# A change to a kernel

A Trainium2 kernel in raw Bass. Each change is traced through the code before it is run; then its result is given, and at the end why.

## The inputs

The reference program's inputs, by name, type and shape:

~~~text
x: float32 [6250, 256]
src: int32 [106250]
dst: int32 [106250]
L0_gnn_W_root: float32 [256, 256]
L0_gnn_W_neigh: float32 [256, 256]
L0_gnn_b: float32 [256]
L0_ffn_router_w1: float32 [256, 128]
L0_ffn_router_b1: float32 [128]
L0_ffn_router_w2: float32 [128, 6]
L0_ffn_router_b2: float32 [6]
L0_ffn_expert_w1: float32 [6, 256, 256]
L0_ffn_expert_b1: float32 [6, 256]
L0_ffn_expert_w2: float32 [6, 256, 256]
L0_ffn_expert_b2: float32 [6, 256]
L0_ffn_expert_w3: float32 [6, 256, 256]
L0_ffn_expert_b3: float32 [6, 256]
~~~

## The kernel

This version passes the check below. Parts that the changes do not touch are left out, as marked.

~~~python
from contextlib import ExitStack
import concourse.bass as bass
from concourse import mybir
F32 = mybir.dt.float32
F16 = mybir.dt.float16
I32 = mybir.dt.int32
I16 = mybir.dt.int16
U32 = mybir.dt.uint32
ALU = mybir.AluOpType
ACT = mybir.ActivationFunctionType
AX_X = mybir.AxisListType.X
P = 128
EPS = 1e-5
SQUARES = 6
HOTS = 6
BANKS = 4
LAG = 3
OFFS = 8
TOP_PAD = 8
GROUP = 4
ALL_ONE = dict(allow_small_or_imprecise_dtypes=True)
class Count:
    def __init__(self):
        self.n = 0
    def up(self, by=1):
        self.n += by
        return self.n
def gnn_moe_kernel(nc, x, src, dst, w_root, w_neigh, b_gnn, rw1, rb1, rw2, rb2,
                   ew1, eb1, ew2, eb2, ew3, eb3, out):
    N, D = x.shape
    E = src.shape[0]
    NE, _, HID = ew1.shape
    RH = rw1.shape[1]
    KD = D // P
    KH = HID // P
    NB = -(-N // P)
    LAST = N - (NB - 1) * P
    FULL, TAIL = divmod(E, P)
    T = FULL + (TAIL > 0)
    C = 8
    TC = -(-T // C)
    TW = C * TC
    R8 = 8
    RT = P // R8
    GG = -(-((TC * P + 2 * NB * (R8 - 1)) // R8) // P)
    HI = GG * R8
    NT = ((E + NB * (R8 - 1)) // R8 + NB * (RT - 1)) // RT
    NTR = -(-NT // R8) * R8
    SPARE_ROW = NTR * RT
    TJ = -(-NT // P)
    W1 = D + 2
    W2 = 2 * D
    CODE = 256
    HALF = 1024
    SLOTS = 24
    BT = 13
    MR = 14
    BY_POOL = (0, 3)
    FIRST = 12
    DIGIT = 64
    ROWS_T = TC + 2
    BY_ACT = 10
    CH = 7
    NCH = -(-NB // CH)
    HD = 3
    HR, XS = 2, 3
    YB, YG, XR = 4, 6, 4
    SPREAD = 150
    AHEAD = 6
    with ExitStack() as ctx:
        def sb(name, shape, dt=F32):
            return ctx.enter_context(nc.sbuf_tensor(name, shape, dt))
        def sem(name):
            return ctx.enter_context(nc.semaphore(name))
        def flat(a):
            return a.rearrange("p c b -> p (c b)")
        xn_table = nc.dram_tensor("xn_table", [NB * P, D], F32, kind="Internal").ap()
        h_table = nc.dram_tensor("h_table", [NB * P, D], F32, kind="Internal").ap()
        edge_list = nc.dram_tensor("edge_list", [SPARE_ROW + C * GG * P, R8], F32, kind="Internal").ap()
        block_of = nc.dram_tensor("block_of", [1, P * TJ], I32, kind="Internal").ap()
        node = sb("node", [P, NB, D])
# ... lines 82 to 95 left out
        def take(n):
            nonlocal taken
            taken += n
            assert taken <= NB * D
            return free[:, taken - n:taken]
# ... lines 101 to 112 left out
        earlier = take(TC // 2).bitcast(F16)
# ... lines 114 to 116 left out
        def take_cb(n=NB):
            return take(C * n).rearrange("p (c b) -> p c b", c=C)
        nrow, cum, row0, before, move, whole_rows = (take_cb() for _ in range(6))
# ... lines 120 to 122 left out
        hot = graph[:, 0:HOTS * P].rearrange("p (r m) -> p r m", m=P)
        idx = graph[:, HOTS * P:HOTS * P + NT].bitcast(U32)
        local = graph[:, HOTS * P + NT:HOTS * P + NT + NTR]
        offs = graph[0:1, HOTS * P + NT + NTR:HOTS * P + NT + NTR + P * TJ].bitcast(I32)
        iota = sb("iota", [P, P])
        ident = sb("ident", [P, P])
        below = sb("below", [P, P])
        ones = sb("ones", [P, P])
# ... lines 131 to 145 left out
        wg = late[:, 0:2 * KD * D].rearrange("p (k n) -> p k n", n=D)
        tmp = late[:, 2 * KD * D:4 * KD * D].rearrange("p (a n) -> p a n", a=2)
        lhs = late[:, 4 * KD * D:6 * KD * D].rearrange("p (a n) -> p a n", a=2)
        bg = late[0:1, 6 * KD * D:6 * KD * D + D]
# ... lines 150 to 155 left out
        ps = [ctx.enter_context(nc.psum_tensor(f"ps{i}", [P, 512], F32)) for i in range(8)]
        at = 0
        def carve_sort(n):
            nonlocal at
            at += n
            return big[:, at - n:at]
# ... lines 162 to 184 left out
        NG = len(groups)
        cut = [0, 4, 7, 10, NG]
        chunks = [range(groups[i][0], groups[j - 1][-1] + 1) for i, j in zip(cut, cut[1:])]
        NS = len(chunks)
        tiles_in = [(2 * P * len(c) + NE * (P - 1)) // P for c in chunks]
        tile0 = [sum(tiles_in[:s]) for s in range(NS + 1)]
        XT = tile0[-1]
        CB, CT = max(len(c) for c in chunks), max(tiles_in)
        assert CT <= P
        W12 = KD * HID + KH * HID + 2 * KH
        REC = W12 + KH * D + D
# ... lines 196 to 218 left out
        NBR = 2 * NE * KH + 1
# ... lines 220 to 246 left out
        WR = 3
# ... lines 248 to 261 left out
        y_table = [nc.dram_tensor(f"y_table{s}", [c * P, D], F32, kind="Internal").ap() for s, c in enumerate(tiles_in)]
# ... lines 263 to 314 left out
        s_one = sem("ones_set")
        s_row = [sem(f"row_in_{i}") for i in range(SLOTS)]
        s_hot = [sem(f"edge_hot_made_{i}") for i in (1, 2)]
        s_sum = [sem(f"tile_summed_{i}") for i in (1, 2)]
# ... lines 319 to 322 left out
        s_rP = sem("root_product")
        s_rA = sem("root_kept")
# ... lines 325 to 380 left out
        N_EDGE_DMA = 2 + 2 * (TAIL > 0)
        slot_i, low3, lane_i = bucket_i, other_i, bucket_f.bitcast(I32)
        def across(a, t0, n, m):
            return a[:, t0:t0 + n, :].unsqueeze(2).to_broadcast([P, n, m // 2, 2])
        def counted(n, m):
            return iota_h[:, 0:m].rearrange("p (m q) -> p m q", q=2).unsqueeze(1).to_broadcast([P, n, m // 2, 2])
        def paired(a):
            return a.rearrange("p t (m q) -> p t m q", q=2)
        def sp_edges(e):
            for t, a, n in ((src_i, src, 1), (dst_i, dst, 2)):
                e.dma_start(t[:, 0:FULL], a[0:P * FULL].rearrange("(p t) -> p t", p=P)).then_inc(s_edges, 16)
                if TAIL:
                    e.wait_ge(s_pads, n)
                    e.dma_start(t[0:TAIL, FULL:T], a[P * FULL:E].rearrange("(p t) -> p t", t=1)).then_inc(s_edges, 16)
            e.dma_start(wg[:, 0:KD, :], w_root.rearrange("(k p) n -> p k n", p=P)).then_inc(s_wg, 16)
            e.dma_start(wg[:, KD:2 * KD, :], w_neigh.rearrange("(k p) n -> p k n", p=P)).then_inc(s_wg, 16)
            e.dma_start(bg[:, :], b_gnn.rearrange("(a n) -> a n", a=1)).then_inc(s_wg, 16)
            e.wait_ge(s_const, 5)
            e.dma_start(edge_list[0:SPARE_ROW, :].rearrange("(p k) a -> p (k a)", p=P),
                        local[:, :]).then_inc(s_zeroed, 16)
            for n, (a, z) in enumerate(((0, FIRST), (FIRST, NB))):
                e.wait_ge(s_digit, 2)
                for h in range(2):
                    e.dma_start(hot_t[TC + h:TC + h + 1, a:z, :], digits[a:z, h, :]).then_inc(s_based[n], 16)
            e.wait_ge(s_xpad, 1)
            e.dma_start(node[:, 0:NB - 1, :], x[0:(NB - 1) * P, :].rearrange("(b p) d -> p b d", p=P)).then_inc(s_x, 16)
            e.dma_start(node[0:LAST, NB - 1, :], x[(NB - 1) * P:N, :]).then_inc(s_x, 16)
            e.wait_ge(s_seg, 1)
            e.dma_start(block_of.rearrange("a (p j) -> p (a j)", p=P), seg_i[:, :]).then_inc(s_offs, 16)
            e.wait_ge(s_offs, 16)
            e.dma_start(offs[:, :], block_of).then_inc(s_offs, 16)
        def pool_edges(e):
            e.iota(iota[:, :], [[1, P]], base=0, channel_multiplier=0, **ALL_ONE).then_inc(s_const, 1)
            e.iota(seg_k[:, :], [[1, TJ]], base=0, channel_multiplier=TJ, **ALL_ONE).then_inc(s_const, 1)
            e.iota(rownum[:, :], [[P, GG]], base=0, channel_multiplier=1, **ALL_ONE).then_inc(s_const, 1)
            e.memset(ones[:, :], 1.0).then_inc(s_const, 1)
            e.memset(local[:, :], 0.0).then_inc(s_const, 1)
            e.memset(ident[:, :], 0.0).then_inc(s_const, 1)
            e.iota(far[:, :], [[CODE, NT - T]], base=0, channel_multiplier=CODE * ((N - NT + T) // P),
# ... lines 420 to 429 left out
            for h, weight in ((0, float(DIGIT)), (1, 1.0)):
                e.wait_ge(s_earlier, 2 + h)
                e.affine_select(out=earlier[0:ROWS_T, :], in_=earlier[0:ROWS_T, :], compare_op=ALU.not_equal,
                                fill=weight, base=-(TC + h), pattern=[[0, TC]],
                                channel_multiplier=1).then_inc(s_earlier, 1)
            e.iota(minus, [[-1, NB]], base=0, channel_multiplier=0, **ALL_ONE).then_inc(s_minus_b, 1)
            e.wait_ge(s_bucket, 3)
            for b in range(NB):
# ... lines 438 to 458 left out
        def pe_edges(e):
# ... lines 460 to 472 left out
            e.wait_ge(s_nrow, 2)
            e.matmul(ps[4][0:NB, 0:C], below[0:NB, 0:NB], small_t[0:NB, 3, :], start=True, stop=True).then_inc(s_row0, 1)
            e.matmul(ps[5][:, 0:C * NB], ones[0:NB, :], flat(nrow_wide)[0:NB, :], start=True, stop=True).then_inc(s_row0, 1)
            e.wait_ge(s_earlier, 4)
            for b in range(NB):
# ... lines 478 to 506 left out
        def act_edges(e):
            for i in range(2):
                e.wait_ge(s_bkt_t, i + 1)
                e.activation(bucket_t[0:TC, i * 512:(i + 1) * 512], ps[i][0:TC, :], ACT.Copy).then_inc(s_bkt_c, 1)
            e.wait_ge(s_minus_b, 1)
            e.wait_ge(s_bucket, 3)
            made = 0
            for b in range(NB):
                if b % 5 not in BY_POOL:
# ... lines 516 to 520 left out
                    if b >= MR:
                        e.wait_ge(s_pick, 2 * (b - MR + 1))
                    e.activation(mask[b % MR], aside[made % 2], ACT.Relu, bias=ones[:, 0:1], scale=-1.0).then_inc(s_maska, 1)
            e.wait_ge(s_code, 1)
            for k in range(TW // BT):
# ... lines 526 to 536 left out
        def act_low(e, c):
            e.wait_ge(s_sorted, (c + 1) * TC // BT)
            if c >= 2:
                e.wait_ge(s_list, c - 1)
            e.activation(lowpart[:, c % 2, :], ps[4 + c % 2][:, HI:2 * HI], ACT.Copy).then_inc(s_lowp, 1)
        def dve_edges(e):
            e.memset(src_i[:, FULL:TW], NB * P).then_inc(s_pads, 1)
            e.memset(dst_i[:, FULL:TW], 0).then_inc(s_pads, 1)
            e.wait_ge(s_const, 1)
            e.tensor_copy(iota_h, iota[:, :]).then_inc(s_wide, 1)
            e.wait_ge(s_edges, 16 * N_EDGE_DMA)
            e.tensor_scalar(bucket_i, src_i, 7, None, ALU.logical_shift_right).then_inc(s_bucket, 1)
# ... lines 549 to 590 left out
            e.tensor_tensor(nrow_wide[0:NB, :, :], ident[0:NB, 0:NB].unsqueeze(1).to_broadcast([NB, C, NB]),
                            fill_t.unsqueeze(2).to_broadcast([NB, C, NB]), ALU.mult).then_inc(s_nrow, 1)
            e.wait_ge(s_v, v.up())
            e.tensor_scalar(need_i, need_i, 3, None, ALU.logical_shift_right).then_inc(s_v, 1)
# ... lines 595 to 604 left out
            e.tensor_tensor(base_i[0:NB, :].rearrange("p (c n) -> p c n", c=C),
                            base_t[0:NB, :].rearrange("p (c n) -> p c n", c=C),
                            off_t.unsqueeze(2).to_broadcast([NB, C, P]), ALU.add).then_inc(s_v, 1)
            e.wait_ge(s_v, v.up())
            e.tensor_scalar(digit_i[0][0:NB, :], base_i[0:NB, :], 6, None, ALU.logical_shift_right).then_inc(s_v, 1)
# ... lines 610 to 632 left out
            e.wait_ge(s_v, v.up())
            e.tensor_copy(high, bucket_i.unsqueeze(2).to_broadcast([P, TW, 2])).then_inc(s_v, 1)
            e.wait_ge(s_v, v.up())
            e.tensor_scalar(bucket_i, dst_i, 3, 8, ALU.bitwise_and, ALU.logical_shift_left).then_inc(s_v, 1)
# ... lines 637 to 646 left out
            e.wait_ge(s_v, v.n)
            e.tensor_copy(low, low_h.unsqueeze(2).to_broadcast([P, TW, 2])).then_inc(s_v, 1)
            v.up()
            for b in range(NB):
# ... lines 651 to 668 left out
            e.wait_ge(s_v, v.up())
            e.tensor_copy(lane_of, lane_i.unsqueeze(2).to_broadcast([P, TW, 2])).then_inc(s_v, 1)
            e.tensor_tensor(col_of, slot_i.unsqueeze(2).to_broadcast([P, TW, 2]),
                            low3.unsqueeze(2).to_broadcast([P, TW, 2]), ALU.add).then_inc(s_v, 1)
            e.wait_ge(s_v, v.up(2))
            e.memset(before[:, 0, :], 0.0).then_inc(s_v, 1)
# ... lines 675 to 691 left out
            e.wait_ge(s_v, v.up())
            e.tensor_tensor(move, before, start_f.unsqueeze(1).to_broadcast([P, C, NB]), ALU.add).then_inc(s_v, 1)
            e.wait_ge(s_v, v.up())
            e.tensor_tensor(move, move, row0, ALU.subtract).then_inc(s_v, 1)
# ... lines 696 to 707 left out
            e.tensor_copy(code_f, high[:, :, 0]).then_inc(s_code, 1)
            e.memset(node[:, NB - 1, :], 0.0).then_inc(s_xpad, 1)
            e.wait_ge(s_wide, 1)
            for k in range(TW // BT):
# ... lines 712 to 723 left out
                for i, part, u in ((0, high, BY_ACT), (1, low, 0)):
                    e.tensor_tensor(paired(hot_col[:, r, u:BT, i, :]), paired(is_col[:, r, u:BT, :]),
                                    across(part, k * BT + u, BT - u, HI), ALU.mult).then_inc(s_hcold, 1)
                if t == 1 and c:
                    dve_list(e, c - 1)
                if t == 3:
                    dve_rows(e, c)
            dve_list(e, C - 1)
            e.tensor_tensor(seen, end_f.unsqueeze(1).to_broadcast([P, TJ, NB]),
                            seg_k[:, :].unsqueeze(2).to_broadcast([P, TJ, NB]), ALU.is_le).then_inc(s_v, 1)
            e.wait_ge(s_v, v.up())
            e.tensor_reduce(seg[:, :], seen, AX_X, ALU.add).then_inc(s_v, 1)
            e.wait_ge(s_v, v.up())
            e.tensor_scalar(seg[:, :], seg[:, :], float(NB - 1), None, ALU.min).then_inc(s_v, 1)
            e.wait_ge(s_v, v.up())
            e.tensor_scalar(seg_i[:, :], seg[:, :], float(W2), None, ALU.mult).then_inc(s_seg, 1)
        def dve_list(e, c):
            e.wait_ge(s_lowp, c + 1)
            e.scalar_tensor_tensor(lists[:, c, :], ps[4 + c % 2][:, 0:HI], float(HALF), lowpart[:, c % 2, :],
                                   ALU.mult, ALU.add).then_inc(s_list, 1)
        def dve_rows(e, c):
            shape = [P, GG, NB + 1]
            a = passed[c % 2]
            if c == 0:
                e.wait_ge(s_const, 3)
            e.tensor_tensor(a, row_at[:, c, :].unsqueeze(1).to_broadcast(shape),
                            rownum[:, :].unsqueeze(2).to_broadcast(shape), ALU.is_le).then_inc(s_v, 1)
            e.wait_ge(s_v, v.up())
            e.tensor_tensor(a, a, jump[:, c, :].unsqueeze(1).to_broadcast(shape), ALU.mult).then_inc(s_v, 1)
            e.wait_ge(s_v, v.up())
            e.tensor_reduce(dest_f[:, c, :], a, AX_X, ALU.add).then_inc(s_v, 1)
            e.wait_ge(s_v, v.up())
            e.tensor_tensor(dest[:, c, :], dest_f[:, c, :], rownum[:, :], ALU.add).then_inc(s_dest, 1)
        def sp_nodes(e):
            e.wait_ge(s_scat, 16 * C * GG)
            e.wait_ge(s_dest, C)
            e.dma_start(loaded_tiles[:, 0:whole, :],
                        tiles_of[0:whole * P, :].rearrange("(j p) q -> p j q", p=P)).then_inc(s_lists, 16)
            if rest:
                e.dma_start(loaded_tiles[0:rest, whole, :], tiles_of[whole * P:NT, :]).then_inc(s_lists, 16)
            for i in XN_ORDER:
                b0, b1 = i * CH, min(NB, i * CH + CH)
                e.wait_ge(*xn_made(b1 - 1))
                e.dma_start(xn_table[b0 * P:b1 * P, :].rearrange("(b p) d -> p b d", p=P),
                            node[:, b0:b1, :]).then_inc(s_xnout, 16)
        BY_SCALE = (1, 4)
        XN_ORDER = (0, 1, 2, 3, 4, 5, 6)
        assert NCH == len(XN_ORDER)
        def xn_made(b):
            if b // CH in BY_SCALE:
                return s_xna, sum(1 for a in range(b + 1) if a // CH in BY_SCALE)
            return s_xn, sum(1 for a in range(b + 1) if a // CH not in BY_SCALE)
        def act_nodes(e):
            e.wait_ge(s_var, 1)
            e.activation(nsc[:, 1, :], nsc[:, 0, :], ACT.Sqrt).then_inc(s_root, 1)
            e.wait_ge(s_minus, 1)
            for b in range(NB):
                if b // CH in BY_SCALE:
                    e.activation(node[:, b, :], node[:, b, :], ACT.Identity, bias=nsc[:, 2, b:b + 1],
                                 scale=rstd[:, b:b + 1]).then_inc(s_xna, 1)
        def dve_rsqrt(e, b0, n):
            var, root, quot = (nsc[:, i, b0:b0 + n] for i in range(3))
            e.reciprocal(quot, root).then_inc(s_v, 1)
            e.wait_ge(s_v, v.up())
            e.tensor_tensor(quot, quot, var, ALU.mult).then_inc(s_v, 1)
            e.wait_ge(s_v, v.up())
            e.tensor_tensor(root, root, quot, ALU.add).then_inc(s_v, 1)
            e.wait_ge(s_v, v.up())
            e.tensor_scalar(root, root, 0.5, None, ALU.mult).then_inc(s_v, 1)
            e.wait_ge(s_v, v.up())
            e.reciprocal(rstd[:, b0:b0 + n], root).then_inc(s_v, 1)
            e.wait_ge(s_v, v.up())
        def dve_nodes(e):
            e.wait_ge(s_x, 32)
            for b in range(NB):
                e.bn_stats(stats[:, b, :], node[:, b, :]).then_inc(s_v, 1)
            e.wait_ge(s_v, v.up(NB))
            for b in range(NB):
# ... lines 802 to 807 left out
            for b in range(NB):
                if b // CH not in BY_SCALE:
                    e.tensor_scalar(node[:, b, :], node[:, b, :], mv[:, b, 0:1], rstd[:, b:b + 1], ALU.subtract,
                                    ALU.mult).then_inc(s_xn, 1)
            e.wait_ge(s_listT, 1)
            e.wait_ge(s_sorted, TW // BT)
            for i in range(-(-TJ // per)):
                a, z = i * 512, min(NT, (i + 1) * 512)
                e.tensor_copy(ci[:, a:z], ps[i][:, 0:z - a]).then_inc(s_v, 1)
                v.up()
# ... lines 818 to 827 left out
            e.wait_ge(s_v, v.up())
            e.tensor_scalar(local[:, 0:NT], cl, -1.0, None, ALU.add).then_inc(s_v, 1)
            e.wait_ge(s_idx, 1)
            e.wait_ge(s_v, v.up())
# ... lines 832 to 836 left out
        STRIDE = NT // (NB + 2)
        def beside(k):
            return k // STRIDE if k % STRIDE == 0 and k // STRIDE <= NB else None
        def rows_in(k, i):
            if i == 0:
                return 16 * (k // SLOTS + 1)
            ring = SLOTS - SQUARES
            return 16 * (len(range(k % ring, NT, SLOTS)) + k // ring + 1)
        def pool_pass(e, i):
            table, ring = ((xn_table, SLOTS), (h_table, SLOTS - SQUARES))[i]
            if i == 0:
                e.wait_ge(s_idx, 1)
                e.wait_ge(s_xnout, 16 * NCH)
                e.wait_ge(s_one, 1)
            else:
                e.wait_ge(s_hout, 16 * NCH)
                e.wait_ge(s_mP, NB)
            for k in range(NT):
                slot = k % ring
                if k >= ring:
                    e.wait_ge(s_sum[i], k - ring + 1)
                row = rows2[:, slot, :] if i else rows1[:, slot, 0:D]
                e.indirect_dma_start(out=row, out_offset=None, in_=table,
                                     in_offset=bass.IndirectOffsetOnAxis(ap=idx[:, k:k + 1], axis=0)
                                     ).then_inc(s_row[slot], 16)
                if i and k == AHEAD:
                    e.wait_ge(s_mclr, NB)
                    e.iota(lane_no, [[0, 1]], base=0, channel_multiplier=1, **ALL_ONE).then_inc(s_pad, 1)
                    e.memset(logits, -1e30).then_inc(s_pad, 1)
        def act_pass(e, i):
            for k in range(NT):
                if i:
                    ring = SLOTS - SQUARES
                    slot, sq = k % ring, ring + k % SQUARES
                    e.wait_ge(s_row[slot], rows_in(k, 1))
                    if k >= SQUARES:
                        e.wait_ge(s_sum[1], k - SQUARES + 1)
                    e.activation(rows2[:, sq, :], rows2[:, slot, :], ACT.Square).then_inc(s_sq, 1)
                    if k == SPREAD:
                        act_spread(e)
                elif beside(k) is not None:
                    act_root(e, beside(k))
        def pe_pass(e, i):
            ring, width = ((SLOTS, W1), (SLOTS - SQUARES, W2))[i]
            for k in range(NT):
                slot, sq = k % ring, ring + k % SQUARES
                moving, out_ = rows1[:, slot, :], ps[k % BANKS][:, 0:width]
                e.wait_ge(s_row[slot], rows_in(k, i))
                e.wait_ge(s_hot[i], k + 1)
                if i:
                    moving = rows2[:, slot:sq + 1:sq - slot, :]
                    out_ = out_.rearrange("p (a w) -> p a w", a=2)
                    e.wait_ge(s_sq, k + 1)
                if k >= BANKS:
                    e.wait_ge(s_add[i], k - BANKS + 1)
                e.matmul(out_, hot[:, k % HOTS, :], moving, start=True, stop=True).then_inc(s_sum[i], 1)
                if i and k == SPREAD:
                    pe_spread(e)
                if i == 0 and beside(k) is not None:
                    pe_root(e, beside(k))
        def dve_places(a):
            z = min(NT, a + OFFS)
            _, places = nc.values_load_multi_w_load_instructions(
                offs[0:1, a:z], engines=[mybir.EngineType.DVE], min_val=0, max_val=(NB - 1) * W2,
                skip_runtime_bounds_check_because="the block's number was limited to NB - 1")
            return dict(zip(range(a, z), places))
        def dve_pass(e, i):
            width = (W1, W2)[i]
            if i:
                e.wait_ge(s_h, NB)
                e.wait_ge(s_mclr, NB)
            else:
                e.wait_ge(s_offs, 32)
            place = dve_places(0)
            for k in range(NT + LAG):
                a = k - LAG
                if a >= 0 and a % OFFS == 0 and a + OFFS < NT:
                    place.update(dve_places(a + OFFS))
                if k < NT:
                    if k >= HOTS:
                        e.wait_ge(s_sum[i], k - HOTS + 1)
                    e.tensor_scalar(hot[:, k % HOTS, :], iota[:, :], local[:, k:k + 1], None,
                                    ALU.is_equal).then_inc(s_hot[i], 1)
                if a >= 0:
                    e.wait_ge(s_sum[i], a + 1)
                    if a:
                        e.wait_ge(s_add[i], a)
                    block = acc[:, bass.ds(place.pop(a), width)]
                    e.tensor_tensor(block, ps[a % BANKS][:, 0:width], block, ALU.add).then_inc(s_add[i], 1)
        def pe_root(e, b):
            if b < NB:
                e.wait_ge(*xn_made(b))
                if b >= 2:
                    e.wait_ge(s_rL, b - 1)
                for j in range(KD):
                    m = e.transpose(ps[4 + b % 2][:, j * P:(j + 1) * P], node[:, b, j * P:(j + 1) * P], ident[:, :])
                m.then_inc(s_rT, 1)
            if b:
                a = b - 1
                e.wait_ge(s_rL, a + 1)
                if a == 0:
                    e.wait_ge(s_wg, 48)
                if a >= 2:
                    e.wait_ge(s_rA, a - 1)
                for j in range(KD):
                    e.matmul(ps[6 + a % 2][:, 0:D], lhs[:, a % 2, j * P:(j + 1) * P], wg[:, j, :], start=(j == 0),
                             stop=False)
                e.matmul(ps[6 + a % 2][:, 0:D], ones[0:1, :], bg[:, :], start=False, stop=True).then_inc(s_rP, 1)
        def act_root(e, b):
            if b < NB:
                e.wait_ge(s_rT, b + 1)
                if b >= 2:
                    e.wait_ge(s_rP, b - 1)
                e.activation(lhs[:, b % 2, 0:D], ps[4 + b % 2][:, 0:D], ACT.Copy).then_inc(s_rL, 1)
            if b:
                a = b - 1
                e.wait_ge(s_rP, a + 1)
                if a == 0:
                    e.wait_ge(s_xnout, 16 * NCH)
                e.activation(node[:, a, :], ps[6 + a % 2][:, 0:D], ACT.Copy).then_inc(s_rA, 1)
        def dve_h(e):
            e.wait_ge(s_add[0], NT)
            e.tensor_copy(deg[:, :], by_block[:, :, D]).then_inc(s_deg, 1)
            e.wait_ge(s_deg, 1)
            e.tensor_scalar(rden[:, :], deg[:, :], 1.0, None, ALU.max).then_inc(s_v, 1)
            e.wait_ge(s_v, v.up())
            e.reciprocal(rden[:, :], rden[:, :]).then_inc(s_v, 1)
            e.tensor_scalar(deg[:, :], deg[:, :], -0.5, None, ALU.mult).then_inc(s_deg, 1)
            e.wait_ge(s_v, v.up())
            for b in range(-1, NB):
                if b + 1 < NB:
                    a = b + 1
                    if a >= HD:
                        e.wait_ge(s_mT, a - HD + 1)
                    e.tensor_scalar(mean[:, a % HD, :], by_block[:, a, 0:D], rden[:, a:a + 1], None,
                                    ALU.mult).then_inc(s_mean, 1)
                if b >= 1:
                    dve_pre(e, b - 1)
            dve_pre(e, NB - 1)
        def dve_pre(e, b):
            e.wait_ge(s_mP, b + 1)
            if b == 0:
                e.wait_ge(s_rA, NB)
            if b >= HD:
                e.wait_ge(s_h, b - HD + 1)
            e.tensor_tensor(pre[:, b % HD, :], ps[HD + b % HD][:, 0:D], node[:, b, :], ALU.add).then_inc(s_pre, 1)
        def pool_h(e):
            e.wait_ge(s_deg, 2)
            for b in range(NB):
                e.memset(by_block[:, b, D:W2], 0.0)
                e.wait_ge(s_h, b + 1)
                e.tensor_scalar(by_block[:, b, 0:D], node[:, b, :], deg[:, b:b + 1], None, ALU.mult).then_inc(s_mclr, 1)
        def pe_h(e):
            for b in range(NB + 1):
                if b < NB:
                    e.wait_ge(s_mean, b + 1)
                    if b >= HD:
                        e.wait_ge(s_mL, b - HD + 1)
                    elif b == 0:
                        e.wait_ge(s_add[0], NT)
                    for j in range(KD):
                        m = e.transpose(ps[b % HD][:, j * P:(j + 1) * P], mean[:, b % HD, j * P:(j + 1) * P],
                                        ident[:, :])
                    m.then_inc(s_mT, 1)
                if b:
                    a = b - 1
                    e.wait_ge(s_mL, a + 1)
                    if a >= HD:
                        e.wait_ge(s_pre, a - HD + 1)
                    for j in range(KD):
                        m = e.matmul(ps[HD + a % HD][:, 0:D], left[:, a % HD, j * P:(j + 1) * P], wg[:, KD + j, :],
                                     start=(j == 0), stop=(j == KD - 1))
                    m.then_inc(s_mP, 1)
        def act_h(e):
            for b in range(NB + 1):
                if b < NB:
                    e.wait_ge(s_mT, b + 1)
                    if b >= HD:
                        e.wait_ge(s_mP, b - HD + 1)
                    e.activation(left[:, b % HD, :], ps[b % HD][:, 0:D], ACT.Copy).then_inc(s_mL, 1)
                if b:
                    a = b - 1
                    e.wait_ge(s_pre, a + 1)
                    e.activation(node[:, a, :], pre[:, a % HD, :], ACT.Relu).then_inc(s_h, 1)
        def sp_h(e):
            for i in range(NCH):
                b0, b1 = i * CH, min(NB, i * CH + CH)
                e.wait_ge(s_h, b1)
                e.dma_start(h_table[b0 * P:b1 * P, :].rearrange("(b p) d -> p b d", p=P),
                            node[:, b0:b1, :]).then_inc(s_hout, 16)
        SORT = ((0,), (1,), (2,), (3, "sums"), (4,), (5,), (6,), (7,), (8,), (9, "places"), (10,), (11, "places"), (12,))
        SORT_SLOWLY = ((0,), (1, 2), (3,), ("sums",), (4,), (5,), (6,), (7,), (8,), (9,), ("places",), (10,), (11,),
                       ("places", 12))
        plan, span_of, span_no = [], {}, {}
        def half_of(g):
            return range(-(-len(groups[g]) // 2))
        def pair_of(g, h):
            return groups[g][2 * h:2 * h + 2]
        def side_work():
            ticks = {}
            def put(t, *stage):
                ticks.setdefault(t, []).append(stage)
            def x1_of(pair, t):
                for j, g in enumerate(pair):
                    put(t + j, "x1", g)
                    for h in half_of(g):
                        put(t + j, "tanh", g, h)
                    put(t + 3 + j, "x2", g)
                return t + 3 + len(pair)
# ... lines 1046 to 1058 left out
            def x1_slowly(pair, t):
                for g in pair:
                    put(t, "x1", g)
                    for h in half_of(g):
                        t += 1
                        put(t, "tanh", g, h)
                    put(t + 2, "x2", g)
                return t + 3
# ... lines 1067 to 1081 left out
            def sort_of(s, t, ticks_of):
                halves = iter(range(2))
                for i, steps in enumerate(ticks_of):
                    for step in steps:
                        if step == "sums":
                            put(t + i, "sums", s)
                        elif step == "places":
                            put(t + i, "places", s, next(halves))
                        else:
                            put(t + i, "sort", s, step)
                return t + len(ticks_of)
            pairs = [[list(range(g, min(g + 2, z))) for g in range(a, z, 2)] for a, z in zip(cut, cut[1:])]
            for i, pair in enumerate(pairs[0]):
                x1_of(pair, 2 * i)
# ... lines 1096 to 1108 left out
        def plan_last_stages():
# ... lines 1110 to 1120 left out
            for k in range(XT):
# ... lines 1122 to 1135 left out
                if s:
                    space = (tiles_in[s] - 4) / len(chunks[s - 1])
                    for i, b in enumerate(chunks[s - 1]):
                        if k - tile0[s] == 4 + int(i * space):
                            plan.append(("bring", b))
                        if k - tile0[s] == min(4 + int(i * space) + 2, tiles_in[s] - 1):
                            plan.append(("back", b))
            for i, b in enumerate(chunks[-1]):
# ... lines 1144 to 1149 left out
        N_EW = 16 * (1 + 3 * NE)
        y_pairs = [list(range(k, min(k + 2, z))) for a, z in zip(tile0, tile0[1:]) for k in range(a, z, 2)]
        pair_no = {k: q for q, pair in enumerate(y_pairs) for k in pair}
        def y_written(q):
            return s_yout[q % (YB // 2)], 16 * (q // (YB // 2) + 1)
        def sp_records(e):
# ... lines 1156 to 1166 left out
            for i in range(NE):
                for at_, a in ((0, ew1), (KD * HID, ew2), (W12, ew3)):
                    e.dma_start(records[:, i, at_:at_ + KH * D].rearrange("p (k n) -> p k n", k=KH),
                                a[i].rearrange("(k p) n -> p k n", p=P)).then_inc(s_ew, 16)
# ... lines 1171 to 1173 left out
        def sp_h_again(e, g):
            b0, n = groups[g][0], len(groups[g])
            if g >= HR:
                e.wait_ge(s_u, g - HR + 1)
            e.dma_start(h_again[:, g % HR, 0:n, :],
                        h_table[b0 * P:(b0 + n) * P, :].rearrange("(b p) d -> p b d", p=P)).then_inc(s_hin[g % HR], 16)
        def sp_x_again(e, g):
            b0, n = groups[g][0], len(groups[g])
            e.wait_ge(s_vv, g + 1)
            if g >= XS:
                e.wait_ge(s_x1, g - XS + 1)
            if g < NG - 1:
                e.dma_start(xn[:, b0:b0 + n, :],
                            x[b0 * P:(b0 + n) * P, :].rearrange("(b p) d -> p b d", p=P)).then_inc(s_xin[g % XS], 16)
            else:
                e.wait_ge(s_vv, NG + 1)
                e.dma_start(xn[0:LAST, b0, :], x[b0 * P:N, :]).then_inc(s_xin[g % XS], 16)
        def sp_last(e):
            for stage, n, *step in plan:
                if stage == "x1":
                    sp_x_again(e, n)
                    if n + HR < NG:
                        sp_h_again(e, n + HR)
                elif stage == "flip" and step[0] == half_of(n)[-1]:
                    b0, m = groups[n][0], len(groups[n])
                    e.wait_ge(s_xn2, b0 + m)
# ... lines 1200 to 1209 left out
        def sp_store(e, b):
            b0 = groups[b // GROUP][0]
            full = b + 1 if b < NB - 1 else b
            e.wait_ge(s_acc, 2 * (b + 1))
            if full > b0:
                e.dma_start(out[b0 * P:full * P, :].rearrange("(b p) d -> p b d", p=P),
                            x1[:, b0:full, :]).then_inc(s_out, 16)
            if b == NB - 1:
                e.dma_start(out[b * P:N, :], x1[0:LAST, b, :]).then_inc(s_out, 16)
        def sp_end(e):
            e.wait_ge(s_out, 16 * (sum(1 for g in groups if min(g[-1] + 1, NB - 1) > g[0]) + 1))
            e.wait_ge(s_hout, 16 * NCH)
            e.wait_ge(s_xnout, 16 * NCH)
            e.wait_ge(s_offs, 32)
            e.wait_ge(s_zeroed, 16)
            e.wait_ge(s_scat, 16 * C * GG)
            for i in range(2):
                e.wait_ge(s_xnout2[i], 16 * len(range(i, NG, 2)))
            for q in range(len(y_pairs) - YB // 2, len(y_pairs)):
                e.wait_ge(*y_written(q))
        def pool_last(e):
            for stage, n, *step in plan:
                if stage == "fetch":
                    pool_fetch(e, n)
                elif stage == "bring":
                    pool_bring(e, n)
        def pool_fetch(e, k):
            s = chunk_of[k]
            last = chunks[s][-1] // GROUP
            e.wait_ge(s_srt, s + 1)
            for g in (last - 1, last):
                e.wait_ge(s_xnout2[g % 2], 16 * (g // 2 + 1))
            if k >= XR:
                e.wait_ge(s_turn, k - XR + 1)
            e.indirect_dma_start(out=xg[:, k % XR, :], out_offset=None, in_=xn_table,
                                 in_offset=bass.IndirectOffsetOnAxis(ap=tok[:, k:k + 1], axis=0)
                                 ).then_inc(s_xg[k % XR], 16)
        def pool_bring(e, b):
            s = [b in c for c in chunks].index(True)
            for c in range(2):
                i = 2 * b + c
                for q in range(pair_no[tile0[s + 1] - 1] - YB // 2 + 1, pair_no[tile0[s + 1] - 1] + 1):
                    e.wait_ge(*y_written(q))
                if i >= YG:
                    e.wait_ge(s_acc, i - YG + 1)
                e.indirect_dma_start(out=y_in[:, i % YG, :], out_offset=None, in_=y_table[s],
                                     in_offset=bass.IndirectOffsetOnAxis(ap=y_row[:, c, b:b + 1], axis=0)
                                     ).then_inc(s_back[i % YG], 16)
# ... lines 1258 to 1297 left out
        def dve_variation(e, g):
            b0, n = groups[g][0], len(groups[g])
            s_part, q_part = (by_block[:, b0:b0 + n, i * D:(i + 1) * D] for i in range(2))
            e.wait_ge(s_hin[g % HR], 16 * (g // HR + 1))
            e.tensor_tensor(s_part, s_part, h_again[:, g % HR, 0:n, :], ALU.mult).then_inc(s_u, 1)
            e.wait_ge(s_u, g + 1)
            e.scalar_tensor_tensor(s_part, s_part, -2.0, q_part, ALU.mult, ALU.add).then_inc(s_vv, 1)
            if g == NG - 1:
                e.wait_ge(s_vv, NG)
                e.memset(q_part, 0.0).then_inc(s_vv, 1)
        def dve_x1(e, g):
            b0, n = groups[g][0], len(groups[g])
            e.wait_ge(s_tanh, b0 + n)
            e.wait_ge(s_xin[g % XS], 16 * (g // XS + 1))
            e.tensor_tensor(x1[:, b0:b0 + n, :], x1[:, b0:b0 + n, :], xn[:, b0:b0 + n, :], ALU.add).then_inc(s_x1, 1)
            e.wait_ge(s_x1, g + 1)
            for b in groups[g]:
                e.bn_stats(stats[:, b, :], x1[:, b, :]).then_inc(s_stat, 1)
        def dve_route(e, g, step):
# ... lines 1317 to 1329 left out
            if step == 5:
# ... lines 1331 to 1335 left out
                e.tensor_tensor(logits[:, b0:b0 + n, 0:NE],
                                ps[6][:, 0:n * TOP_PAD].rearrange("p (i m) -> p i m", m=TOP_PAD)[:, :, 0:NE],
                                wide_b2.unsqueeze(1).to_broadcast([P, n, NE]), ALU.add).then_inc(s_lga, 1)
        def dve_sort(e, s, step):
            blocks, nt = chunks[s], tiles_in[s]
# ... lines 1341 to 1366 left out
            elif step == 2:
                e.wait_ge(s_v, v.n)
                e.tensor_tensor(pk, lg, top[:, 0:n, 0:1].to_broadcast(shape), ALU.subtract).then_inc(s_so, 1)
                e.tensor_tensor(s_d, top[:, 0:n, 1], top[:, 0:n, 0], ALU.subtract).then_inc(s_so, 1)
            elif step == 3:
# ... lines 1372 to 1419 left out
            elif step == 6:
                e.tensor_tensor(plc, cum_, tot, ALU.subtract).then_inc(s_v, 1)
                e.wait_ge(s_v, v.up())
                e.tensor_tensor(plc, plc, off.unsqueeze(2).to_broadcast(by_expert), ALU.add).then_inc(s_v, 1)
                e.wait_ge(s_v, v.up())
                e.tensor_tensor(place[:, 0:NE * n], place[:, 0:NE * n], ps[7][:, 0:NE * n], ALU.add).then_inc(s_v, 1)
# ... lines 1426 to 1452 left out
            elif step in (8, 10):
# ... lines 1454 to 1456 left out
                e.tensor_tensor(th[:, 1, :, :], iota[:, 0:nt].unsqueeze(1).to_broadcast(wide),
                                tile_f[:, c, 0:n].unsqueeze(2).to_broadcast(wide), ALU.is_equal).then_inc(s_v, 1)
                e.wait_ge(s_v, v.up())
                if s == 0 and c == 0:
# ... lines 1461 to 1477 left out
        def act_last(e):
            for stage, n, *step in plan:
# ... lines 1480 to 1488 left out
                elif stage == "flip":
# ... lines 1490 to 1494 left out
                    e.activation(xnT[n % 2][:, j:j + m, :, :].rearrange("p b k m -> p (b k m)"), ps[4][:, 0:m * D],
                                 ACT.Copy).then_inc(s_xnM, 1)
                elif stage == "route":
                    act_route(e, n, step[0])
# ... lines 1499 to 1508 left out
                elif stage == "turn":
                    e.wait_ge(s_turn, n + 1)
                    if n >= 2:
                        e.wait_ge(s_l1, n - 1)
                    e.activation(xT[:, n % 2, :], ps[0][:, 0:D], ACT.Copy).then_inc(s_moved, 1)
                elif stage == "layer1":
                    e.wait_ge(s_l1, n + 1)
# ... lines 1516 to 1532 left out
        def act_spread(e):
            e.wait_ge(s_bT, 1)
            e.activation(bias_cols, ps[5][:, 0:NBR], ACT.Copy).then_inc(s_b3a, 1)
            e.wait_ge(s_b3a, 1)
            for i in range(2):
                e.activation(records[:, :, W12 - 2 * KH + i * KH:W12 - KH + i * KH],
                             bias_cols[:, i * NE * KH:(i + 1) * NE * KH].rearrange("p (e k) -> p e k", e=NE),
                             ACT.Copy).then_inc(s_b3a, 1)
            e.wait_ge(s_b3, 1)
            e.activation(wide_b2, ps[4][:, 0:NE], ACT.Copy).then_inc(s_b3a, 1)
            for i in range(NE):
                e.wait_ge(s_b3, i + 2)
                e.activation(records[:, i, W12 + KH * D:REC], ps[6 + i % 2][:, 0:D], ACT.Copy).then_inc(s_b3a, 1)
        def act_route(e, g, step):
            blocks = groups[g]
            n = len(blocks)
            if step == 0 and g in span_of:
                b0, m = span_of[g]
                e.wait_ge(s_ag, span_no[g] + 1)
                e.activation(nsc[:, 1, b0:b0 + m], nsc[:, 0, b0:b0 + m], ACT.Sqrt).then_inc(s_sq2, 1)
            elif step == 3:
                e.wait_ge(s_rh, g + 1)
                if g:
                    e.wait_ge(s_lg, g)
                e.activation(rh[:, 0:n * P], ps[5][:, 0:n * P], ACT.Relu, bias=br1).then_inc(s_rha, 1)
        def pe_last(e):
            e.wait_ge(s_add[1], NT)
            for stage, n, *step in plan:
# ... lines 1561 to 1581 left out
                elif stage == "layer2":
                    e.wait_ge(s_h1, n + 1)
                    if n:
                        e.wait_ge(s_h2, n)
                    pe_layer(e, n, ps[2], KD * HID, h1[:, n % 2, :]).then_inc(s_l2, 1)
                elif stage == "layer3":
                    e.wait_ge(s_rec, chunk_of[n] + 1)
# ... lines 1589 to 1599 left out
        def pe_spread(e):
            e.wait_ge(s_rw, 96)
            e.transpose(ps[5][:, 0:NBR], bias_rows, ident[0:NBR, 0:NBR]).then_inc(s_bT, 1)
            e.matmul(ps[4][:, 0:NE], ones[0:1, :], row_b2, start=True, stop=True).then_inc(s_b3, 1)
            e.wait_ge(s_ew, N_EW)
            for i in range(NE):
                if i >= 2:
                    e.wait_ge(s_b3a, 4 + i - 1)
                e.matmul(ps[6 + i % 2][:, 0:D], ones[0:1, :], row_b3[:, i * D:(i + 1) * D], start=True,
                         stop=True).then_inc(s_b3, 1)
        def pe_layer(e, k, bank, left_at, moving):
            for m in range(KH):
                for j in range(KD):
                    at_ = left_at + j * HID + m * P
                    t = e.matmul(bank[:, m * P:(m + 1) * P], wbuf[:, k % WR, at_:at_ + P], moving[:, j * P:(j + 1) * P],
                                 start=(j == 0), stop=(j == KD - 1))
            return t
        def pe_flip(e, g, h):
            if (g, h) == (0, 0):
                e.wait_ge(s_b3a, 4 + NE)
            else:
                e.wait_ge(s_xnM, moves[g] + h)
            for i, b in enumerate(pair_of(g, h)):
                e.wait_ge(s_xn2, b + 1)
                for k in range(KD):
                    at_ = (i * KD + k) * P
                    m = e.transpose(ps[4][:, at_:at_ + P], xn[:, b, k * P:(k + 1) * P], ident[:, :])
            m.then_inc(s_xnT, 1)
# ... lines 1628 to 1645 left out
        def pe_sums(e, s):
            n = len(chunks[s])
            e.wait_ge(s_som, s + 1)
            if s:
                e.wait_ge(s_srt, s)
            e.matmul(ps[7][:, 0:NE * n], below[:, :], member[:, 0:NE * n], start=True, stop=True)
            e.matmul(ps[7][:, 256:256 + NE * n], ones[:, :], member[:, 0:NE * n], start=True,
                     stop=True).then_inc(s_sob, 1)
        def pe_places(e, s, c):
            n, nt = len(chunks[s]), tiles_in[s]
            th = tile_hot[:, 0:2 * n * nt].rearrange("p (a b j) -> p a b j", a=2, b=n)
            e.wait_ge(s_lhot, 2 * s + c + 1)
            for i in range(n):
                m = e.matmul(ps[7][:, 0:2 * nt].rearrange("p (a j) -> p a j", a=2), lane_hot[:, i, :],
                             th[:, :, i, :], start=(c == 0 and i == 0), stop=(c == 1 and i == n - 1))
            m.then_inc(s_tokp, 1)
        block = ctx.enter_context(nc.Block())
        @block.sync
        def _(e):
            sp_edges(e)
            sp_nodes(e)
            sp_h(e)
            sp_records(e)
            sp_last(e)
            sp_end(e)
        @block.tensor
        def _(e):
            pe_edges(e)
            pe_pass(e, 0)
            pe_h(e)
            pe_pass(e, 1)
            pe_last(e)
        @block.vector
        def _(e):
            dve_edges(e)
            dve_nodes(e)
            dve_pass(e, 0)
            dve_h(e)
            dve_pass(e, 1)
            dve_last(e)
        @block.scalar
        def _(e):
            act_edges(e)
            act_nodes(e)
            act_pass(e, 0)
            act_h(e)
            act_pass(e, 1)
            act_last(e)
        @block.gpsimd
        def _(e):
            pool_edges(e)
            pool_pass(e, 0)
            pool_h(e)
            pool_pass(e, 1)
            pool_last(e)
_INS = ["x", "src", "dst", "L0_gnn_W_root", "L0_gnn_W_neigh", "L0_gnn_b", "L0_ffn_router_w1", "L0_ffn_router_b1",
        "L0_ffn_router_w2", "L0_ffn_router_b2", "L0_ffn_expert_w1", "L0_ffn_expert_b1", "L0_ffn_expert_w2",
        "L0_ffn_expert_b2", "L0_ffn_expert_w3", "L0_ffn_expert_b3"]
def kernel(**inputs):
# ... lines 1705 to 1709 left out
    for name in _INS:
        a = np.ascontiguousarray(inputs[name])
        arrays[f"in_{name}"] = a
        args.append(nc.dram_tensor(f"in_{name}", a.shape, mybir.dt.from_np(a.dtype), kind="ExternalInput").ap())
    args.append(nc.dram_tensor("result", arrays["in_x"].shape, F32, kind="ExternalOutput").ap())
# ... lines 1715 to 1718 left out
~~~

## The check

Each version is built for the chip and then run in the instruction-level simulator with its race detector on. The run must end, and the outputs must be finite and agree with the reference within bounds. A version can fail by a data race, a semaphore race, a deadlock, NaN or inf, wrong values, a read of memory that it has not written, or a refusal by the build. The simulator fills memory that was never written with NaN and refuses most reads of bytes that still belong to an earlier tile. The race detector takes semaphore waits and drains, with what follows from them, as order. Queue order serves between TensorE's matmuls and transposes, except in the row-tile case below; on another engine it does not order a compute instruction's write after an earlier compute instruction's read, whatever the distance. It also counts as data races, when nothing orders them, two engines on one PSUM bank and 32-partition quadrant, reads included; two matmuls from different row tiles of one tiling mode into one bank and quadrant; and two Pool instructions in which different Q7 cores both read or both write the same 16 partitions, the cores being counted from each operand's start partition. A wait on an engine's compute instruction covers its earlier compute instructions. Most reads of SBUF or PSUM bytes last written under another tensor's name are refused, padding included.

## Change 1, to the kernel above

~~~diff
--- before.py
+++ after.py
@@ -882,13 +882,17 @@
                 slot, sq = k % ring, ring + k % SQUARES
                 moving, out_ = rows1[:, slot, :], ps[k % BANKS][:, 0:width]
                 e.wait_ge(s_row[slot], rows_in(k, i))
-                e.wait_ge(s_hot[i], k + 1)
+                if k % 2 == 0:
+                    e.wait_ge(s_hot[i], k // 2 + 1)
                 if i:
                     moving = rows2[:, slot:sq + 1:sq - slot, :]
                     out_ = out_.rearrange("p (a w) -> p a w", a=2)
                     e.wait_ge(s_sq, k + 1)
                 if k >= BANKS:
                     e.wait_ge(s_add[i], k - BANKS + 1)
+                if i == 0:
+                    e.matmul(ps[7][:, D:W2], hot[:, k % HOTS, :], ones[:, :].unsqueeze(1).to_broadcast([P, KD, P]),
+                             start=True, stop=True)
                 e.matmul(out_, hot[:, k % HOTS, :], moving, start=True, stop=True).then_inc(s_sum[i], 1)
                 if i and k == SPREAD:
                     pe_spread(e)
@@ -912,10 +916,12 @@
                 a = k - LAG
                 if a >= 0 and a % OFFS == 0 and a + OFFS < NT:
                     place.update(dve_places(a + OFFS))
-                if k < NT:
+                if k < NT and k % 2 == 0:
+                    n = min(2, NT - k)
                     if k >= HOTS:
-                        e.wait_ge(s_sum[i], k - HOTS + 1)
-                    e.tensor_scalar(hot[:, k % HOTS, :], iota[:, :], local[:, k:k + 1], None,
+                        e.wait_ge(s_sum[i], k + n - HOTS)
+                    e.tensor_tensor(hot[:, k % HOTS:k % HOTS + n, :], iota[:, :].unsqueeze(1).to_broadcast([P, n, P]),
+                                    local[:, k:k + n].unsqueeze(2).to_broadcast([P, n, P]),
                                     ALU.is_equal).then_inc(s_hot[i], 1)
                 if a >= 0:
                     e.wait_ge(s_sum[i], a + 1)
@@ -936,12 +942,12 @@
                 e.wait_ge(s_rL, a + 1)
                 if a == 0:
                     e.wait_ge(s_wg, 48)
-                if a >= 2:
-                    e.wait_ge(s_rA, a - 1)
+                if a:
+                    e.wait_ge(s_rA, a)
                 for j in range(KD):
-                    e.matmul(ps[6 + a % 2][:, 0:D], lhs[:, a % 2, j * P:(j + 1) * P], wg[:, j, :], start=(j == 0),
+                    e.matmul(ps[6][:, 0:D], lhs[:, a % 2, j * P:(j + 1) * P], wg[:, j, :], start=(j == 0),
                              stop=False)
-                e.matmul(ps[6 + a % 2][:, 0:D], ones[0:1, :], bg[:, :], start=False, stop=True).then_inc(s_rP, 1)
+                e.matmul(ps[6][:, 0:D], ones[0:1, :], bg[:, :], start=False, stop=True).then_inc(s_rP, 1)
         def act_root(e, b):
             if b < NB:
                 e.wait_ge(s_rT, b + 1)
@@ -953,7 +959,7 @@
                 e.wait_ge(s_rP, a + 1)
                 if a == 0:
                     e.wait_ge(s_xnout, 16 * NCH)
-                e.activation(node[:, a, :], ps[6 + a % 2][:, 0:D], ACT.Copy).then_inc(s_rA, 1)
+                e.activation(node[:, a, :], ps[6][:, 0:D], ACT.Copy).then_inc(s_rA, 1)
         def dve_h(e):
             e.wait_ge(s_add[0], NT)
             e.tensor_copy(deg[:, :], by_block[:, :, D]).then_inc(s_deg, 1)
~~~

### Trace

1. The diff, hunk by hunk.
 - `pe_pass`: the `s_hot[i]` wait moves to even `k`, with target `k // 2 + 1`.
 - `pe_pass`, `i == 0`: a new matmul writes `ps[7][:, D:W2]` from `hot[:, k % HOTS, :]` and a broadcast of `ones`. It increments nothing.
 - `dve_pass`: one `tensor_tensor` makes two one-hot rows per even `k`, in slots `k % 6` to `k % 6 + n`. It waits for `s_sum[i]` at `k + n - HOTS` and increments `s_hot[i]` once.
 - `pe_root` and `act_root`: the product uses only `ps[6]`, and the wait becomes `s_rA >= a` for `a >= 1`.

2. Does the matmul for each `k` find its row made?
 - DVE at k=0 writes slots 0 and 1, and `s_hot` becomes 1. At k=2 it writes slots 2 and 3, giving 2. At k=4 it writes slots 4 and 5, giving 3.
 - PE at k=0 waits for 1. At k=1 it has no wait, but the instruction it waited for at k=0 wrote both slots. At k=2 it waits for 2.
 - A middle trip, k=100: pair 50 raises the count to 51, and PE waits for 51.
 - If NT is odd, the last even k is NT-1, with `n = min(2, NT - k)` = 1. The count is (NT-1)//2+1, as PE asks.
 - Each pass has its own semaphore, so no count carries over. No other printed line waits on `s_hot`.

3. Can a pair overwrite a row still being read?
 - At k=6, n=2 the wait is `s_sum >= 2`: matmuls 0 and 1 are complete, and they read slots 0 and 1.
 - At k=100 the slots are 4 and 5, last used by rows 94 and 95. The wait is for 96, which covers row 95.
 - With n=1 the wait is k-5, which covers row k-6, the only one overwritten.
 - HOTS is 6 and k is even, so `k % HOTS + n` never exceeds 6.
 - The new matmul also reads the slot, but it is issued before the counted matmul of the same k. A wait on an engine's compute instruction covers its earlier compute instructions, so `s_sum` covers that read too.
 - Pass 1 writes slots 0 to 5 without a wait at k<6. `dve_h` began with `e.wait_ge(s_add[0], NT)`, and each add had waited for its `s_sum[0]`. That closes the reuse.

4. Do the longer waits make a cycle?
 - DVE at even k wants matmul k-5 complete, and then at `a = k - 3` wants matmul k-3.
 - PE at matmul j wants add j-4 and the row for j. Add j-4 is issued at DVE iteration j-1; the row at iteration j or j-1.
 - At k=6: DVE wants matmuls 0 and 1, whose rows were made at iteration 0 and which have no bank wait. Then add 3 wants matmul 3, whose row was made at iteration 2.
 - At k=8: the pair wants `s_sum >= 4`, so matmul 3 again. Add 5 wants matmul 5, which wants `s_add >= 2`, done at iteration 4.
 - Trailing trips k=NT..NT+2 only add. Every demand points to an earlier iteration, so no cycle forms here.

5. Is the new DVE operation legal and are its inputs written?
 - Both inputs are SBUF views shaped [P, n, P], as is the output slice. All start at partition 0, so the Trainium skill's hazard of two SBUF inputs in different quadrants does not arise.
 - `th[:, 1, ...]` in `dve_sort` uses the same `is_equal` form with two broadcasts.
 - `local[:, 0:NT]` is written by `e.tensor_scalar(local[:, 0:NT], cl, -1.0, ...)`, followed by `e.wait_ge(s_v, v.up())`. Index k+n never passes NT.

6. The new matmul: bounds and inputs.
 - Its output spans D columns from D to 2D. Pass 1 already writes width W2 = 2D into a 512-column bank, so the end is in range. One bank is used, and KD*P = D moving columns match D output columns.
 - Output is [P, D] and moving is [P, KD, P]: equal element counts, unequal rank. Elsewhere the code rearranges matmul outputs to the moving shape, as in `out_.rearrange("p (a w) -> p a w", a=2)`. Does a builder check refuse the difference? No printed line shows one; this remains a residual risk.
 - `ones` is a separate buffer set by Pool's `memset(ones[:, :], 1.0)`. `pe_edges` waits `s_earlier >= 4`, raised by a later Pool `affine_select`, so the memset is covered on the PE queue. All 128 partitions were written.
 - `hot` is ready through step 2. The values are finite and nothing reads the product.

7. Does the new matmul meet another engine in bank 7?
 - During pass 0 DVE reads `ps[0]` to `ps[3]`. ACT reads `ps[4]`, `ps[5]` and now only `ps[6]`. Bank 7 is left to PE.
 - Earlier bank users are partly in omitted lines (`pe_edges`, `dve_edges`). Ordering is nevertheless visible. The first `s_hot` increment follows all earlier DVE work.
 - For ACT: `s_row` follows Pool's `s_xnout >= 16 * NCH`, which follows SP's `xn_made` waits, including `s_xna` for chunks 1 and 4. Those ACT operations come after all of `act_edges`.
 - Afterwards `pe_h` uses banks 0 to 5. `pe_spread` and `pe_sums` write bank 7 from PE itself, with `start=True`, so the queue orders the writes.
 - Clearing written bits is confined to bank 7, so no accumulation group in bank 6 is disturbed.

8. Single-buffered `ps[6]`.
 - b=1: a=0, with no `s_rA` wait; no earlier root product occupies the bank.
 - b=2: a=1 waits `s_rA >= 1`, so ACT's read of product 0 is complete before the first write.
 - b=NB: a=NB-1 waits for NB-1, so product NB-2 has been copied.
 - Does this block both engines? `s_rA = b-1` comes from `act_root(b-1)`, which needs `s_rP >= b-1` from `pe_root(b-1)`, already issued. `act_root(1)` also wants `s_xnout`, which the SP queue supplies and pass 0 already needed. No cycle.
 - The `s_rL`/`s_rP` guards of `lhs` are untouched: `act_root(b)` still waits `s_rP >= b - 1`.
 - The last copy of `ps[6]` is ordered before `pe_spread` by `dve_pre`'s `s_rA >= NB`, then `s_pre`, `s_h`, and pass 1's `s_hot`.

9. Are the final results preserved? `hot` holds the same comparison of `iota` with `local`, the counted matmul is unchanged, and root products go through another bank to the same `node` blocks. The edge sums and their order stay as they were.

10. Forecast. No race, cycle, unwritten read or value change follows from the printed lines. The riskiest new access is the write to `ps[7][:, D:W2]`. Against ACT it is closed by `node[:, a, :], ps[6][:, 0:D]` in `act_root` and, for earlier phases, by the `s_xnout` chain. The remaining doubt is a refusal over the matmul's unequal operand ranks. A pass is expected.

Verdict before the run: it passes the check (chance of passing: 80 in 100).

### Result

The version passed the check. It also gave the right result on a Trainium2 chip.

## Why change 1 passed

A near version failed with a data race:

~~~text
PsumBankConflict: PSUM bank conflict (core 0): Activation READ(ps7) and the earlier PE WRITE(ps7) both use PSUM bank 7, partitions 0-31, and nothing orders them: the earlier instruction is PE instruction #1428 and engine Activation is only synchronized with PE instructions through #1421.
Prior Instruction I-2213 :  PE Matmult wait:S[tile_added_1]>=35 out=[dt.float32@ps7_set+256:[[512, 128], [1, 256]]] in=[dt.float32@ones_set:[[128, 128], [0, 2], [1, 128]], dt.float32@graph_set+256:[[3422, 128], [1, 128]]] start_tensor_calc=True stop_tensor_calc=True tile_size=(128, 128) tile_position=(0, 0) 
[cut]
~~~

From that version to this one:

~~~diff
--- before.py
+++ after.py
@@ -943,10 +943,10 @@
                 if a == 0:
                     e.wait_ge(s_wg, 48)
-                if a >= 2:
-                    e.wait_ge(s_rA, a - 1)
+                if a:
+                    e.wait_ge(s_rA, a)
                 for j in range(KD):
-                    e.matmul(ps[6 + a % 2][:, 0:D], lhs[:, a % 2, j * P:(j + 1) * P], wg[:, j, :], start=(j == 0),
+                    e.matmul(ps[6][:, 0:D], lhs[:, a % 2, j * P:(j + 1) * P], wg[:, j, :], start=(j == 0),
                              stop=False)
-                e.matmul(ps[6 + a % 2][:, 0:D], ones[0:1, :], bg[:, :], start=False, stop=True).then_inc(s_rP, 1)
+                e.matmul(ps[6][:, 0:D], ones[0:1, :], bg[:, :], start=False, stop=True).then_inc(s_rP, 1)
         def act_root(e, b):
             if b < NB:
@@ -960,5 +960,5 @@
                 if a == 0:
                     e.wait_ge(s_xnout, 16 * NCH)
-                e.activation(node[:, a, :], ps[6 + a % 2][:, 0:D], ACT.Copy).then_inc(s_rA, 1)
+                e.activation(node[:, a, :], ps[6][:, 0:D], ACT.Copy).then_inc(s_rA, 1)
         def dve_h(e):
             e.wait_ge(s_add[0], NT)
~~~

The added matmul `e.matmul(ps[7][:, D:W2], hot[:, k % HOTS, :], ...)` increments nothing and runs for every `k` of pass 0. The place it could most easily break is PSUM bank 7. Before the change, root products alternated over `ps[6 + a % 2]`, so for odd `a` ACT read `ps[7][:, 0:D]`.

The near version kept that alternation and failed: "Activation READ(ps7) and the earlier PE WRITE(ps7) both use PSUM bank 7, partitions 0-31, and nothing orders them". The printed write is `ps7_set+256` with `ones_set` and `graph_set+256` as inputs, which is the added matmul on `hot`. ACT was synchronized only through PE #1421, while the write was #1428. Disjoint columns do not help: the check's rule, and the PSUM page of the Trainium skill, count a conflict per bank and 32-partition quadrant, whichever columns are touched.

This version moves the root product and its copy to `ps[6][:, 0:D]`, so among the printed lines of pass 0 only PE touches bank 7. The price is a single buffer, and `if a: e.wait_ge(s_rA, a)` pays it: product `a` starts only after copies 0 to `a - 1` have completed.

The pairing of one-hot rows holds because the wait `s_sum[i] >= k + n - HOTS` covers both overwritten slots, and the uncounted matmul is queued before the counted one of the same `k`.

The trace in hindsight. Steps 7 and 8 decided it: ACT's root copy reads only `ps[6]`, and `s_rA >= a` guards the single buffer. Recounted: at b=2, a=1 waits for 1; at b=NB, a=NB-1 waits for NB-1. Steps 2 and 3 also recount: k=6 waits for 2, k=100 for 96, and the row count at k=100 is 51.

Step 6 left the ranks [P, D] against [P, KD, P] open; the build accepted them. Step 7 relied on the omitted parts of `pe_edges` and `dve_edges` for earlier bank 7 users, tied only through the waits it lists; the pass settles this for the checker, and the separate chip run gave the right result.

To carry over. When a change adds a matmul into unused columns of a PSUM bank, list every other engine's reads and writes of that bank and quadrant, in the same phase and in any other that nothing orders against it, since disjoint columns give no protection. If a buffer is moved to another bank to make room, recount its reuse wait for the reduced number of buffers.
